# A change to a kernel

A Trainium2 kernel in raw Bass. Each change is traced through the code before it is run; then its result is given, and at the end why.

## The kernel

This version passes the check below.

~~~python
from contextlib import ExitStack
import concourse.bass as bass
from concourse import mybir
F32 = mybir.dt.float32
F32R = mybir.dt.float32r
I32 = mybir.dt.int32
ALU = mybir.AluOpType
ACT = mybir.ActivationFunctionType
P = 128
NF = 27
D = 128
B = 512
TILES = B // P
SLOTS = 32
QUADS = P // 4
ROWS = NF // 2
PAIRS = ROWS * NF
ONEHOT_ROWS = 1000
CHUNKS = 8
TP = ONEHOT_ROWS // CHUNKS
ONEHOT = [0, 1, 2, 5, 8, 16, 18, 20, 21]
GATHERED = [f for f in range(NF) if f not in ONEHOT]
SLOT_FEATURE = GATHERED + ONEHOT[::-1]
NG, NO = len(GATHERED), len(ONEHOT)
SHARED_TILES = 4
GROUPS = (NG + 4) // 4
QB = 4
TS = 120
IDS_PARTS = [range(0, 1), range(1, 2), range(2, 4), range(4, NO)]
RAW = 4
ONEHOT_CHUNKS = 12
SPLIT = 2
WARM_START = 6
ROW_TILES = 3
FILLS = QUADS // (2 * QB)
BESIDE = [
    ["turn.1.2", "turn.1.3", "turn.1.4", "spread.0 lower.0 turn.2.0"],
    ["upper.0", "fold.0 turn.2.1", "layer1.0 turn.2.2",
     "spread.1 lower.1 upper.1 layer2.0 turn.2.3 layer3.0 turn.2.4 fold.1"],
    ["layer1.1", "turn.3.0", "turn.3.1",
     "spread.2 lower.2 upper.2 layer2.1 turn.3.2 layer3.1 fold.2 layer1.2 turn.3.3 layer2.2 layer3.2 turn.3.4"],
    ["", "", "", "spread.3 lower.3 upper.3 warm.8 fold.3 layer1.3 layer2.3 layer3.3"],
]
def step_order():
    def turns(t):
        return [("turn", t, g) for g in range(GROUPS)] if t < TILES else []
    def layers(t):
        return [(name, t) for name in ("fold", "layer1", "layer2", "layer3")] if t >= 0 else []
    order = []
    first = turns(0)
    for o in range(NO):
        order.append(("lookup", o))
        if o >= NO - 1 - GROUPS and first:
            order.append(first.pop(0))
    order += first
    order += [("turn", 1, g) for g in range(2)]
    for t, beside in enumerate(BESIDE):
        for n, steps in enumerate(beside):
            order.append(("dots", t, n))
            for step in steps.split():
                name, *at = step.split(".")
                order.append((name, *(int(a) for a in at)))
    return order
def group_slots(t, g):
    return range(4 * g, min(4 * g + 4, NG if t < SHARED_TILES else NG + 1))
def samples_of(o):
    return SHARED_TILES * P if o == NO - 1 else B
def table_parts(o):
    return [slice(0, CHUNKS // 2), slice(CHUNKS // 2, CHUNKS)] if o == 0 else [slice(0, CHUNKS)]
def parts_through(o):
    return sum(len(table_parts(n)) for n in range(o + 1))
def fold_order():
    order = []
    for r in range(ROWS):
        for c in range(NF):
            order.append((14 + r, c) if c < 14 + r else (c - 13, r))
    return order
def dlrm_tower(nc, ids_pt, ids_oh, tables, dense_t, w1, b1, w2, b2, w3, out):
    N1, N2 = w1.shape[1], w2.shape[1]
    K1 = w1.shape[0]
    KT = (K1 + P - 1) // P
    KL = K1 - (KT - 1) * P
    ZL = PAIRS - (KT - 1) * P
    M1, M2 = N1 // P, N2 // P
    with ExitStack() as ctx:
        def sb(name, shape, dt=F32):
            return ctx.enter_context(nc.sbuf_tensor(name, shape, dt))
        def ps(name, shape):
            return ctx.enter_context(nc.psum_tensor(name, shape, F32))
        def sem(name):
            return ctx.enter_context(nc.semaphore(name))
        ident = sb("ident", [P, P])
        fold_mask = sb("fold_mask", [P, ROWS, ROWS], I32)
        first_row = sb("first_row", [P, 1])
        ids_sb = sb("ids_sb", [P, TILES * NF], I32)
        ids_row = sb("ids_row", [P, NO, B], I32)
        ids_rel = sb("ids_rel", [P, 2, B])
        rows = sb("rows", [P, ROW_TILES, NG + 1, D])
        table = sb("table", [P, RAW, CHUNKS, D])
        table_hi = sb("table_hi", [P, SPLIT, CHUNKS, D], F32R)
        table_lo = sb("table_lo", [P, SPLIT, CHUNKS, D], F32R)
        onehot = sb("onehot", [P, ONEHOT_CHUNKS, B], F32R)
        emb_t = sb("emb_t", [P, TILES, QUADS, 4, SLOTS])
        dots = sb("dots", [P, NF, QUADS])
        dots_t = sb("dots_t", [P, NF, SLOTS])
        fold = sb("fold", [P, ROWS, NF])
        feat_t = sb("feat_t", [P, KT, B])
        w1_sb = sb("w1_sb", [P, KT, N1])
        w2_sb = sb("w2_sb", [P, M1, N2])
        w3_sb = sb("w3_sb", [P, M2])
        b1_sb = sb("b1_sb", [P, M1])
        b2_sb = sb("b2_sb", [P, M2])
        h1 = sb("h1", [P, M1, P])
        h2 = sb("h2", [P, M2, P])
        y_sb = sb("y_sb", [1, B])
        emb_ps = ps("emb_ps", [P, 2, 512])
        dots_ps = ps("dots_ps", [P, 2, 2, 512])
        layer_ps = [ps("layer_v_ps", [P, 512]), ps("layer_s_ps", [P, 512])]
        y_ps = layer_ps[0][0:1, 0:P]
        ids_in = sem("ids_in")
        ids_row_in = [sem(f"ids_row{n}_in") for n in range(len(IDS_PARTS))]
        table_in = [[sem(f"table{o}_{part}_in") for part in range(len(table_parts(o)))] for o in range(NO)]
        ids_shifted = sem("ids_shifted")
        weights_in = sem("weights_in")
        hi_made = sem("hi_made")
        lo_made = sem("lo_made")
        rows_in = [[sem(f"rows{t}_{g}_in") for g in range(GROUPS)] for t in range(TILES)]
        consts_set = sem("consts_set")
        consts_made = sem("consts_made")
        pads_zeroed = sem("pads_zeroed")
        onehot_made = sem("onehot_made")
        onehot_used = sem("onehot_used")
        lookup_copied = sem("lookup_copied")
        rows_turned = sem("rows_turned")
        turn_copied = sem("turn_copied")
        dots_filled = sem("dots_filled")
        dots_copied_v = sem("dots_copied_v")
        dots_copied_s = sem("dots_copied_s")
        dots_turned = sem("dots_turned")
        fold_base = sem("fold_base")
        fold_made = sem("fold_made")
        fold_turned = sem("fold_turned")
        feat_copied = sem("feat_copied")
        h1_summed = sem("h1_summed")
        h1_done_v = sem("h1_done_v")
        h1_done_s = sem("h1_done_s")
        h2_summed = sem("h2_summed")
        h2_done_v = sem("h2_done_v")
        h2_done_s = sem("h2_done_s")
        y_summed = sem("y_summed")
        y_copied = sem("y_copied")
        y_out = sem("y_out")
        order = step_order()
        turn_use = {s[1:]: n for n, s in enumerate(s for s in order if s[0] == "turn")}
        def lookup_ps(o):
            return dots_ps[:, o // 2 % 2, o % 2, :]
        def fold_ps(t):
            return (emb_ps[:, 0, :], emb_ps[:, 1, :]) if t == TILES - 1 else layer_ps
        def h1_ps(t, n):
            if t == TILES - 1:
                return dots_ps[:, n // 2, n % 2, 0:P]
            return layer_ps[n % 2][:, n // 2 * P:(n // 2 + 1) * P]
        def h1_order(t):
            return list(range(M1)) if t == TILES - 1 else [*range(0, M1, 2), *range(1, M1, 2)]
        def h1_ready(t, n):
            own = h1_order(t).index(n if t == TILES - 1 else M1 - 2 + n % 2)
            return t * M1 + own + 1
        def dots_src(j, n):
            return (dots_ps[32 * j:32 * j + 32, n % 2, :, 0:QB * 4 * NF]
                    .rearrange("p k (q j g) -> p k q j g", q=QB, j=4)[:, :, :, j, :])
        def dots_dst(j, fill):
            quads = slice(fill * 2 * QB, (fill + 1) * 2 * QB)
            return dots[32 * j:32 * j + 32, :, quads].rearrange("p g (k q) -> p k q g", k=2)
        block = ctx.enter_context(nc.Block())
        def load_table(sp, o):
            src = tables[ONEHOT[o]].rearrange("(p c) d -> p c d", c=CHUNKS)
            for part, chunks in enumerate(table_parts(o)):
                arrived = table_in[o][part]
                sp.dma_start(table[0:TS, o % RAW, chunks, :], src[0:TS, chunks]).then_inc(arrived, 16)
                sp.dma_start(table[TS:TP, o % RAW, chunks, :], src[TS:TP, chunks]).then_inc(arrived, 16)
        def load_ids(sp, n):
            part = IDS_PARTS[n]
            sp.dma_start(ids_row[:, part.start:part.stop, :].rearrange("p o b -> p (o b)"),
                         ids_oh[part.start * B:part.stop * B].partition_broadcast(P)).then_inc(ids_row_in[n], 16)
        def load_weights(sp):
            sp.dma_start(w1_sb[:, 0:KT - 1, :],
                         w1[0:(KT - 1) * P, :].rearrange("(k p) n -> p k n", p=P)).then_inc(weights_in, 16)
            sp.dma_start(w1_sb[0:KL, KT - 1, :], w1[(KT - 1) * P:K1, :]).then_inc(weights_in, 16)
            sp.dma_start(w2_sb[:, :, :], w2.rearrange("(k p) n -> p k n", p=P)).then_inc(weights_in, 16)
            sp.dma_start(feat_t[ZL:KL, KT - 1, :], dense_t).then_inc(weights_in, 16)
            sp.dma_start(w3_sb[:, :], w3).then_inc(weights_in, 16)
            sp.dma_start(b1_sb[:, :], b1).then_inc(weights_in, 16)
            sp.dma_start(b2_sb[:, :], b2).then_inc(weights_in, 16)
        @block.sync
        def _(sp):
            sp.dma_start(ids_sb[:, :], ids_pt).then_inc(ids_in, 16)
            load_ids(sp, 0)
            load_table(sp, 0)
            load_ids(sp, 1)
            load_table(sp, 1)
            load_ids(sp, 2)
            load_table(sp, 2)
            load_table(sp, 3)
            load_ids(sp, 3)
            for o in range(RAW, NO):
                sp.wait_ge(lo_made, parts_through(o - RAW))
                load_table(sp, o)
                if o == RAW + 1:
                    load_weights(sp)
            sp.wait_ge(y_copied, TILES)
            sp.dma_start(out.rearrange("b o -> o b"), y_sb[:, :]).then_inc(y_out, 16)
            sp.wait_ge(y_out, 16)
        @block.gpsimd
        def _(pool):
            nc.gpsimd.memset(ident[:, :], 0.0).then_inc(consts_set, 1)
            nc.gpsimd.memset(fold_mask[:, :, :], 1).then_inc(consts_set, 1)
            nc.gpsimd.iota(first_row[:, :], [[0, 1]], base=0, channel_multiplier=-CHUNKS,
                           allow_small_or_imprecise_dtypes=True).then_inc(consts_made, 1)
            pool.wait_ge(consts_set, 2)
            nc.gpsimd.affine_select(out=ident[:, :], in_=ident[:, :], compare_op=ALU.not_equal, fill=1.0,
                                    base=0, pattern=[[-1, P]], channel_multiplier=1).then_inc(consts_made, 1)
            nc.gpsimd.affine_select(out=fold_mask[:, :, :], in_=fold_mask[:, :, :], compare_op=ALU.is_ge, fill=0.0,
                                    base=0, pattern=[[-1, ROWS], [1, ROWS]],
                                    channel_multiplier=0).then_inc(consts_made, 1)
            pool.wait_ge(ids_in, 16)
            for t in range(TILES):
                if t >= ROW_TILES:
                    pool.wait_ge(rows_turned, turn_use[t - ROW_TILES, GROUPS - 1] + 1)
                for g in range(GROUPS):
                    for slot in group_slots(t, g):
                        at = t * NF + SLOT_FEATURE[slot]
                        nc.gpsimd.indirect_dma_start(
                            rows[:, t % ROW_TILES, slot, :], None, tables[SLOT_FEATURE[slot]],
                            bass.IndirectOffsetOnAxis(ap=ids_sb[:, at:at + 1], axis=0)).then_inc(rows_in[t][g], 16)
        @block.tensor
        def _(pe):
            def warm_up(count):
                for _ in range(count):
                    nc.tensor.matmul(layer_ps[1][:, 0:P], ident[:, :], ident[:, :], start=True, stop=True)
            def lookup(o):
                if o >= 4:
                    pe.wait_ge(lookup_copied, o - 3)
                bank = lookup_ps(o)[:, 0:samples_of(o)]
                steps = [(part, c) for c in range(CHUNKS) for part in (table_hi, table_lo)]
                if o == 0:
                    steps = [(part, c) for half in table_parts(o) for part in (table_hi, table_lo)
                             for c in range(half.start, half.stop)]
                for n, (part, c) in enumerate(steps):
                    for i, chunks in enumerate(table_parts(o)):
                        if c == chunks.start:
                            pe.wait_ge(hi_made if part is table_hi else lo_made, parts_through(o - 1) + i + 1)
                    if part is table_hi:
                        pe.wait_ge(onehot_made, o * CHUNKS + c + 1)
                    mm = nc.tensor.matmul(bank, part[0:TP, o % SPLIT, c, :],
                                          onehot[0:TP, (o * CHUNKS + c) % ONEHOT_CHUNKS, 0:samples_of(o)],
                                          start=(n == 0), stop=(n == len(steps) - 1))
                    if part is table_lo:
                        mm.then_inc(onehot_used, 1)
            def turn(t, g):
                n = turn_use[t, g]
                if n >= 2:
                    pe.wait_ge(turn_copied, n - 1)
                bank = emb_ps[:, n % 2, :]
                pe.wait_ge(rows_in[t][g], 16 * len(group_slots(t, g)))
                for i, slot in enumerate(group_slots(t, g)):
                    mm = nc.tensor.transpose(bank[:, i * P:(i + 1) * P],
                                             rows[:, t % ROW_TILES, slot, :], ident[:, :])
                mm.then_inc(rows_turned, 1)
            def dots_fill(t, fill):
                n = t * FILLS + fill
                if fill == 0:
                    pe.wait_ge(lookup_copied, NO)
                    pe.wait_ge(turn_copied, turn_use[t, GROUPS - 1] + 1)
                if n >= 2:
                    pe.wait_ge(dots_copied_v, n - 1)
                    pe.wait_ge(dots_copied_s, n - 1)
                for q in range(2 * QB):
                    i = fill * 2 * QB + q
                    at = (q % QB) * 4 * NF
                    mm = nc.tensor.matmul(dots_ps[:, n % 2, q // QB, at:at + 4 * NF],
                                          emb_t[:, t, i, :, :].rearrange("d j s -> d (j s)"),
                                          emb_t[:, t, i, :, 0:NF],
                                          start=True, stop=True)
                mm.then_inc(dots_filled, 1)
            def turn_fold(t):
                pairs = fold[:, :, :].rearrange("p r c -> p (r c)")
                pe.wait_ge(fold_made, t + 1)
                if 1 <= t < TILES - 1:
                    pe.wait_ge(y_copied, t)
                for k in range(KT):
                    m = min(P, PAIRS - k * P)
                    at = 0 if k == KT - 1 else k * P
                    to = fold_ps(t)[k == KT - 1][0:m, at:at + P]
                    mm = nc.tensor.transpose(to, pairs[:, k * P:k * P + m], ident[:, :])
                mm.then_inc(fold_turned, 1)
            def layer1(t):
                if t == 0:
                    pe.wait_ge(weights_in, 16 * 7)
                pe.wait_ge(feat_copied, 2 * t + 2)
                for n in h1_order(t):
                    for k in range(KT):
                        rows_k = P if k < KT - 1 else KL
                        mm = nc.tensor.matmul(h1_ps(t, n), w1_sb[0:rows_k, k, n * P:(n + 1) * P],
                                              feat_t[0:rows_k, k, t * P:(t + 1) * P],
                                              start=(k == 0), stop=(k == KT - 1))
                    mm.then_inc(h1_summed, 1)
            def layer2(t):
                if t == TILES - 1:
                    pe.wait_ge(y_copied, t)
                ks = h1_order(t)
                for n in range(M2):
                    for k in ks:
                        if n == 0:
                            done = t * M1 // 2 + (k // 2 + 1 if t == TILES - 1 else M1 // 2)
                            pe.wait_ge((h1_done_v, h1_done_s)[k % 2], done)
                        mm = nc.tensor.matmul(layer_ps[n][:, 0:P], w2_sb[:, k, n * P:(n + 1) * P],
                                              h1[:, k, :], start=(k == ks[0]), stop=(k == ks[-1]))
                    mm.then_inc(h2_summed, 1)
            def layer3(t):
                for k in range(M2):
                    pe.wait_ge((h2_done_v, h2_done_s)[k], t + 1)
                    mm = nc.tensor.matmul(y_ps, w3_sb[:, k:k + 1], h2[:, k, :],
                                          start=(k == 0), stop=(k == M2 - 1))
                mm.then_inc(y_summed, 1)
            pe.wait_ge(consts_made, 3)
            warm_up(WARM_START)
            for step, *at in order:
                if step == "lookup":
                    lookup(*at)
                elif step == "turn":
                    turn(*at)
                elif step == "dots":
                    dots_fill(*at)
                elif step == "fold":
                    turn_fold(*at)
                elif step == "layer1":
                    layer1(*at)
                elif step == "layer2":
                    layer2(*at)
                elif step == "layer3":
                    layer3(*at)
                elif step == "warm":
                    warm_up(*at)
        @block.scalar
        def _(act):
            def split_table(o):
                if o >= SPLIT:
                    act.wait_ge(onehot_used, (o - SPLIT + 1) * CHUNKS)
                for part, chunks in enumerate(table_parts(o)):
                    act.wait_ge(table_in[o][part], 32)
                    nc.scalar.copy(table_hi[0:TP, o % SPLIT, chunks, :],
                                   table[0:TP, o % RAW, chunks, :]).then_inc(hi_made, 1)
            def shift_ids(o):
                act.wait_ge(ids_row_in[[o in part for part in IDS_PARTS].index(True)], 16)
                if o == 0:
                    act.wait_ge(consts_made, 3)
                if o >= 2:
                    act.wait_ge(onehot_made, (o - 1) * CHUNKS)
                n = samples_of(o)
                nc.scalar.activation(ids_rel[0:TP, o % 2, 0:n], ids_row[0:TP, o, 0:n], ACT.Identity,
                                     bias=first_row[0:TP, :]).then_inc(ids_shifted, 1)
            def copy_lookup(o):
                act.wait_ge(onehot_used, (o + 1) * CHUNKS)
                if o == 0:
                    act.wait_ge(pads_zeroed, 1)
                n = samples_of(o)
                nc.scalar.copy(emb_t[:, 0:n // P, :, :, NF - 1 - o].rearrange("d t i j -> d t j i"),
                               lookup_ps(o)[:, 0:n].rearrange("d (t j i) -> d t j i", j=4, i=QUADS)
                               ).then_inc(lookup_copied, 1)
            def copy_turned(t, g):
                use, n = turn_use[t, g], len(group_slots(t, g))
                act.wait_ge(rows_turned, use + 1)
                nc.scalar.copy(emb_t[:, t, :, :, 4 * g:4 * g + n].rearrange("d i j s -> d s j i"),
                               emb_ps[:, use % 2, 0:n * P].rearrange("d (s j i) -> d s j i", s=n, j=4)
                               ).then_inc(turn_copied, 1)
            def copy_dots(t, fill):
                n = t * FILLS + fill
                act.wait_ge(dots_filled, n + 1)
                if t >= 1 and fill == 0:
                    act.wait_ge(dots_turned, 2 * t)
                for j in (2, 3):
                    last = nc.scalar.copy(dots_dst(j, fill), dots_src(j, n))
                last.then_inc(dots_copied_s, 1)
            def lower(t):
                act.wait_ge(dots_turned, 2 * t + 1)
                if t >= 1:
                    act.wait_ge(fold_turned, t)
                nc.scalar.copy(fold[:, :, :], dots_t[:, NF - ROWS:NF, 0:NF]).then_inc(fold_base, 1)
            def copy_fold(t):
                act.wait_ge(fold_turned, t + 1)
                nc.scalar.copy(feat_t[0:ZL, KT - 1, t * P:(t + 1) * P], fold_ps(t)[1][0:ZL, 0:P]).then_inc(feat_copied, 1)
            def layer1(t):
                if t == 0:
                    act.wait_ge(weights_in, 16 * 7)
                else:
                    act.wait_ge(y_summed, t)
                for n in range(1, M1, 2):
                    act.wait_ge(h1_summed, h1_ready(t, n))
                    nc.scalar.activation(h1[:, n, :], h1_ps(t, n), ACT.Relu,
                                         bias=b1_sb[:, n:n + 1]).then_inc(h1_done_s, 1)
            def layer2(t):
                act.wait_ge(h2_summed, t * M2 + 2)
                nc.scalar.activation(h2[:, 1, :], layer_ps[1][:, 0:P], ACT.Relu,
                                     bias=b2_sb[:, 1:2]).then_inc(h2_done_s, 1)
            def layer3(t):
                act.wait_ge(y_summed, t + 1)
                nc.scalar.copy(y_sb[:, t * P:(t + 1) * P], y_ps).then_inc(y_copied, 1)
            for o in range(2):
                shift_ids(o)
                split_table(o)
            for step, *at in order:
                if step == "lookup":
                    copy_lookup(*at)
                    if at[0] + 2 < NO:
                        split_table(at[0] + 2)
                        shift_ids(at[0] + 2)
                elif step == "turn":
                    copy_turned(*at)
                elif step == "dots":
                    copy_dots(*at)
                elif step == "lower":
                    lower(*at)
                elif step == "fold":
                    copy_fold(*at)
                elif step == "layer1":
                    layer1(*at)
                elif step == "layer2":
                    layer2(*at)
                elif step == "layer3":
                    layer3(*at)
        @block.vector
        def _(dve):
            nc.vector.memset(emb_t[:, :, :, :, NF:SLOTS].rearrange("d t i j s -> d (t i j) s"), 0.0).then_inc(pads_zeroed, 1)
            def lower_part(o, part):
                chunks = table_parts(o)[part]
                dve.wait_ge(hi_made, parts_through(o - 1) + part + 1)
                nc.vector.tensor_tensor(table_lo[0:TP, o % SPLIT, chunks, :], table[0:TP, o % RAW, chunks, :],
                                        table_hi[0:TP, o % SPLIT, chunks, :].bitcast(F32),
                                        ALU.subtract).then_inc(lo_made, 1)
            def make_onehot(o, chunks):
                dve.wait_ge(ids_shifted, o + 1)
                for c in range(chunks.start, chunks.stop):
                    n = o * CHUNKS + c
                    if n >= ONEHOT_CHUNKS:
                        dve.wait_ge(onehot_used, n - ONEHOT_CHUNKS + 1)
                    cols = slice(0, samples_of(o))
                    nc.vector.tensor_single_scalar(onehot[0:TP, n % ONEHOT_CHUNKS, cols], ids_rel[0:TP, o % 2, cols],
                                                   float(c), op=ALU.is_equal).then_inc(onehot_made, 1)
            def copy_dots(t, fill):
                n = t * FILLS + fill
                dve.wait_ge(dots_filled, n + 1)
                if t >= 1 and fill == 0:
                    dve.wait_ge(dots_turned, 2 * t)
                for j in (0, 1):
                    last = nc.vector.tensor_copy(dots_dst(j, fill), dots_src(j, n))
                last.then_inc(dots_copied_v, 1)
            def spread(t):
                dve.wait_ge(dots_copied_v, (t + 1) * FILLS)
                dve.wait_ge(dots_copied_s, (t + 1) * FILLS)
                if t >= 1:
                    dve.wait_ge(fold_base, t)
                    dve.wait_ge(fold_made, t)
                for rows_of in (slice(NF - ROWS, NF), slice(0, ROWS)):
                    nc.vector.transpose(dots_t[:, rows_of, :].rearrange("p g s -> p (g s)"),
                                        dots[:, rows_of, :].rearrange("p g i -> p (g i)")
                                        ).then_inc(dots_turned, 1)
            def upper(t):
                dve.wait_ge(dots_turned, 2 * t + 2)
                dve.wait_ge(fold_base, t + 1)
                nc.vector.copy_predicated(fold[:, :, 14:NF], fold_mask[:, :, :],
                                          dots_t[:, 0:ROWS, 1:1 + ROWS]).then_inc(fold_made, 1)
            def copy_fold(t):
                cols = slice(t * P, (t + 1) * P)
                dve.wait_ge(fold_turned, t + 1)
                nc.vector.tensor_copy(feat_t[:, 0:KT - 1, cols],
                                      fold_ps(t)[0][:, 0:(KT - 1) * P].rearrange("p (k b) -> p k b", b=P)
                                      ).then_inc(feat_copied, 1)
            def layer1(t):
                if t == 0:
                    dve.wait_ge(weights_in, 16 * 7)
                else:
                    dve.wait_ge(y_summed, t)
                for n in range(0, M1, 2):
                    dve.wait_ge(h1_summed, h1_ready(t, n))
                    nc.vector.tensor_scalar(h1[:, n, :], h1_ps(t, n), b1_sb[:, n:n + 1], 0.0,
                                            ALU.add, ALU.max).then_inc(h1_done_v, 1)
            def layer2(t):
                dve.wait_ge(h2_summed, t * M2 + 1)
                nc.vector.tensor_scalar(h2[:, 0, :], layer_ps[0][:, 0:P], b2_sb[:, 0:1], 0.0,
                                        ALU.add, ALU.max).then_inc(h2_done_v, 1)
            for step, *at in order:
                if step == "lookup":
                    o = at[0]
                    for part, chunks in enumerate(table_parts(o)):
                        if o == 0:
                            make_onehot(o, chunks)
                            lower_part(o, part)
                        else:
                            lower_part(o, part)
                            make_onehot(o, chunks)
                elif step == "dots":
                    copy_dots(*at)
                elif step == "spread":
                    spread(*at)
                elif step == "upper":
                    upper(*at)
                elif step == "fold":
                    copy_fold(*at)
                elif step == "layer1":
                    layer1(*at)
                elif step == "layer2":
                    layer2(*at)
def kernel(**inputs):
    import numpy as np
    import concourse.bacc as bacc
    from concourse.bass_utils import run_bass_kernel_spmd as run
    nc = bacc.Bacc("TRN2", target_bir_lowering=False, num_devices=1)
    arrays = {}
    def given(name, a):
        a = np.ascontiguousarray(a)
        arrays["in_" + name] = a
        return nc.dram_tensor("in_" + name, a.shape, mybir.dt.from_np(a.dtype), kind="ExternalInput").ap()
    ids = np.asarray(inputs["ids"])
    w1 = np.asarray(inputs["W_top1"])
    pair = []
    for a, b in fold_order():
        hi, lo = max(SLOT_FEATURE[a], SLOT_FEATURE[b]), min(SLOT_FEATURE[a], SLOT_FEATURE[b])
        pair.append(hi * (hi - 1) // 2 + lo)
    order = pair + list(range(PAIRS, w1.shape[0]))
    args = [
        given("ids_pt", ids.reshape(TILES, P, NF).transpose(1, 0, 2).reshape(P, TILES * NF)),
        given("ids_oh", ids.T[ONEHOT].reshape(NO * B)),
        [given(f"tbl_{f}", inputs[f"tbl_{f}"]) for f in range(NF)],
        given("dense_t", np.asarray(inputs["dense_ctx"]).T),
        given("w1", w1[order]),
        given("b1", np.asarray(inputs["b_top1"]).reshape(-1, P).T),
        given("w2", inputs["W_top2"]),
        given("b2", np.asarray(inputs["b_top2"]).reshape(-1, P).T),
        given("w3", np.asarray(inputs["W_top3"]).reshape(-1, P).T),
    ]
    out = nc.dram_tensor("out_y", (B, 1), F32, kind="ExternalOutput").ap()
    dlrm_tower(nc, *args, out)
    r = run(nc, [arrays], core_ids=[0])
    return r.results[0]["out_y"]
~~~

## The check

Each version is built for the chip and then run in the instruction-level simulator with its race detector on. The run must end, and the outputs must be finite and agree with the reference within bounds. A version can fail by a data race, a semaphore race, a deadlock, NaN or inf, wrong values, a read of memory that it has not written, or a refusal by the build. The simulator fills memory that was never written with NaN and refuses most reads of bytes that still belong to an earlier tile.

## Change 1, to the kernel above

~~~diff
--- before.py
+++ after.py
@@ -36,10 +36,10 @@
 BESIDE = [
     ["turn.1.2", "turn.1.3", "turn.1.4", "spread.0 lower.0 turn.2.0"],
     ["upper.0", "fold.0 turn.2.1", "layer1.0 turn.2.2",
-     "spread.1 lower.1 upper.1 layer2.0 turn.2.3 layer3.0 turn.2.4 fold.1"],
+     "spread.1 lower.1 upper.1 layer2.0 turn.2.3 fold.1 layer3.0 turn.2.4"],
     ["layer1.1", "turn.3.0", "turn.3.1",
-     "spread.2 lower.2 upper.2 layer2.1 turn.3.2 layer3.1 fold.2 layer1.2 turn.3.3 layer2.2 layer3.2 turn.3.4"],
-    ["", "", "", "spread.3 lower.3 upper.3 warm.8 fold.3 layer1.3 layer2.3 layer3.3"],
+     "spread.2 lower.2 upper.2 layer2.1 turn.3.2 fold.2 layer3.1 layer1.2 turn.3.3 layer2.2 turn.3.4"],
+    ["layer3.2", "", "", "spread.3 lower.3 upper.3 warm.8 fold.3 layer1.3 layer2.3 layer3.3"],
 ]
 def step_order():
     def turns(t):
@@ -131,7 +131,7 @@
         onehot_made = sem("onehot_made")
         onehot_used = sem("onehot_used")
         lookup_copied = sem("lookup_copied")
-        rows_turned = sem("rows_turned")
+        turned = sem("turned")
         turn_copied = sem("turn_copied")
         dots_filled = sem("dots_filled")
         dots_copied_v = sem("dots_copied_v")
@@ -139,8 +139,7 @@
         dots_turned = sem("dots_turned")
         fold_base = sem("fold_base")
         fold_made = sem("fold_made")
-        fold_turned = sem("fold_turned")
-        feat_copied = sem("feat_copied")
+        last_fold_copied = sem("last_fold_copied")
         h1_summed = sem("h1_summed")
         h1_done_v = sem("h1_done_v")
         h1_done_s = sem("h1_done_s")
@@ -151,11 +150,16 @@
         y_copied = sem("y_copied")
         y_out = sem("y_out")
         order = step_order()
-        turn_use = {s[1:]: n for n, s in enumerate(s for s in order if s[0] == "turn")}
+        emb_use = {step: n for n, step in enumerate(s for s in order if s[0] in ("turn", "fold"))}
         def lookup_ps(o):
             return dots_ps[:, o // 2 % 2, o % 2, :]
-        def fold_ps(t):
-            return (emb_ps[:, 0, :], emb_ps[:, 1, :]) if t == TILES - 1 else layer_ps
+        def fold_ps(t, k):
+            n = emb_use["fold", t]
+            if t == TILES - 1 and k == KT - 1:
+                return emb_ps[:, (n + 1) % 2, 0:P]
+            return emb_ps[:, n % 2, k * P:(k + 1) * P]
+        def fold_ps_full(t):
+            return emb_ps[:, emb_use["fold", t] % 2, 0:(KT - 1) * P].rearrange("p (k b) -> p k b", b=P)
         def h1_ps(t, n):
             if t == TILES - 1:
                 return dots_ps[:, n // 2, n % 2, 0:P]
@@ -225,7 +229,7 @@
             pool.wait_ge(ids_in, 16)
             for t in range(TILES):
                 if t >= ROW_TILES:
-                    pool.wait_ge(rows_turned, turn_use[t - ROW_TILES, GROUPS - 1] + 1)
+                    pool.wait_ge(turned, emb_use["turn", t - ROW_TILES, GROUPS - 1] + 1)
                 for g in range(GROUPS):
                     for slot in group_slots(t, g):
                         at = t * NF + SLOT_FEATURE[slot]
@@ -257,7 +261,7 @@
                     if part is table_lo:
                         mm.then_inc(onehot_used, 1)
             def turn(t, g):
-                n = turn_use[t, g]
+                n = emb_use["turn", t, g]
                 if n >= 2:
                     pe.wait_ge(turn_copied, n - 1)
                 bank = emb_ps[:, n % 2, :]
@@ -265,12 +269,12 @@
                 for i, slot in enumerate(group_slots(t, g)):
                     mm = nc.tensor.transpose(bank[:, i * P:(i + 1) * P],
                                              rows[:, t % ROW_TILES, slot, :], ident[:, :])
-                mm.then_inc(rows_turned, 1)
+                mm.then_inc(turned, 1)
             def dots_fill(t, fill):
                 n = t * FILLS + fill
                 if fill == 0:
                     pe.wait_ge(lookup_copied, NO)
-                    pe.wait_ge(turn_copied, turn_use[t, GROUPS - 1] + 1)
+                    pe.wait_ge(turn_copied, emb_use["turn", t, GROUPS - 1] + 1)
                 if n >= 2:
                     pe.wait_ge(dots_copied_v, n - 1)
                     pe.wait_ge(dots_copied_s, n - 1)
@@ -285,18 +289,21 @@
             def turn_fold(t):
                 pairs = fold[:, :, :].rearrange("p r c -> p (r c)")
                 pe.wait_ge(fold_made, t + 1)
-                if 1 <= t < TILES - 1:
-                    pe.wait_ge(y_copied, t)
+                n = emb_use["fold", t]
+                pe.wait_ge(turn_copied, n if t == TILES - 1 else n - 1)
                 for k in range(KT):
                     m = min(P, PAIRS - k * P)
-                    at = 0 if k == KT - 1 else k * P
-                    to = fold_ps(t)[k == KT - 1][0:m, at:at + P]
-                    mm = nc.tensor.transpose(to, pairs[:, k * P:k * P + m], ident[:, :])
-                mm.then_inc(fold_turned, 1)
+                    mm = nc.tensor.transpose(fold_ps(t, k)[0:m, :], pairs[:, k * P:k * P + m], ident[:, :])
+                mm.then_inc(turned, 1)
             def layer1(t):
                 if t == 0:
                     pe.wait_ge(weights_in, 16 * 7)
-                pe.wait_ge(feat_copied, 2 * t + 2)
+                pe.wait_ge(turn_copied, emb_use["fold", t] + 1)
+                if t == TILES - 1:
+                    pe.wait_ge(last_fold_copied, 1)
+                elif t >= 1:
+                    pe.wait_ge(h2_done_s, t)
+                    pe.wait_ge(y_copied, t)
                 for n in h1_order(t):
                     for k in range(KT):
                         rows_k = P if k < KT - 1 else KL
@@ -368,8 +375,8 @@
                                lookup_ps(o)[:, 0:n].rearrange("d (t j i) -> d t j i", j=4, i=QUADS)
                                ).then_inc(lookup_copied, 1)
             def copy_turned(t, g):
-                use, n = turn_use[t, g], len(group_slots(t, g))
-                act.wait_ge(rows_turned, use + 1)
+                use, n = emb_use["turn", t, g], len(group_slots(t, g))
+                act.wait_ge(turned, use + 1)
                 nc.scalar.copy(emb_t[:, t, :, :, 4 * g:4 * g + n].rearrange("d i j s -> d s j i"),
                                emb_ps[:, use % 2, 0:n * P].rearrange("d (s j i) -> d s j i", s=n, j=4)
                                ).then_inc(turn_copied, 1)
@@ -384,11 +391,14 @@
             def lower(t):
                 act.wait_ge(dots_turned, 2 * t + 1)
                 if t >= 1:
-                    act.wait_ge(fold_turned, t)
+                    act.wait_ge(turned, emb_use["fold", t - 1] + 1)
                 nc.scalar.copy(fold[:, :, :], dots_t[:, NF - ROWS:NF, 0:NF]).then_inc(fold_base, 1)
             def copy_fold(t):
-                act.wait_ge(fold_turned, t + 1)
-                nc.scalar.copy(feat_t[0:ZL, KT - 1, t * P:(t + 1) * P], fold_ps(t)[1][0:ZL, 0:P]).then_inc(feat_copied, 1)
+                cols = slice(t * P, (t + 1) * P)
+                act.wait_ge(turned, emb_use["fold", t] + 1)
+                if t < TILES - 1:
+                    nc.scalar.copy(feat_t[:, 0:KT - 1, cols], fold_ps_full(t))
+                nc.scalar.copy(feat_t[0:ZL, KT - 1, cols], fold_ps(t, KT - 1)[0:ZL, :]).then_inc(turn_copied, 1)
             def layer1(t):
                 if t == 0:
                     act.wait_ge(weights_in, 16 * 7)
@@ -469,12 +479,10 @@
                 dve.wait_ge(fold_base, t + 1)
                 nc.vector.copy_predicated(fold[:, :, 14:NF], fold_mask[:, :, :],
                                           dots_t[:, 0:ROWS, 1:1 + ROWS]).then_inc(fold_made, 1)
-            def copy_fold(t):
-                cols = slice(t * P, (t + 1) * P)
-                dve.wait_ge(fold_turned, t + 1)
-                nc.vector.tensor_copy(feat_t[:, 0:KT - 1, cols],
-                                      fold_ps(t)[0][:, 0:(KT - 1) * P].rearrange("p (k b) -> p k b", b=P)
-                                      ).then_inc(feat_copied, 1)
+            def copy_last_fold(t):
+                dve.wait_ge(turned, emb_use["fold", t] + 1)
+                nc.vector.tensor_copy(feat_t[:, 0:KT - 1, t * P:(t + 1) * P],
+                                      fold_ps_full(t)).then_inc(last_fold_copied, 1)
             def layer1(t):
                 if t == 0:
                     dve.wait_ge(weights_in, 16 * 7)
@@ -504,8 +512,8 @@
                     spread(*at)
                 elif step == "upper":
                     upper(*at)
-                elif step == "fold":
-                    copy_fold(*at)
+                elif step == "fold" and at[0] == TILES - 1:
+                    copy_last_fold(*at)
                 elif step == "layer1":
                     layer1(*at)
                 elif step == "layer2":
~~~

### Trace

1. The diff, hunk by hunk.
- BESIDE: `fold.1` now precedes `layer3.0`, `fold.2` precedes `layer3.1`, and `layer3.2` moves behind dots(3,0).
- Semaphores: `rows_turned` and `fold_turned` merge into `turned`. `feat_copied` goes and `last_fold_copied` is new.
- `emb_use` numbers turns and folds together. `fold_ps` moves from `layer_ps` to `emb_ps`, and `fold_ps_full` is new.
- Pool: its wait uses `turned`.
- PE `turn`, `dots_fill`: renamed counts.
- PE `turn_fold`: waits on `turn_copied` instead of `y_copied`.
- PE `layer1`: waits on `turn_copied`, `last_fold_copied`, `h2_done_s`, `y_copied`.
- ACT: `copy_turned` and `lower` renamed. `copy_fold` makes both copies for t<3.
- DVE: only the last fold is copied, by `copy_last_fold`.

2. The numbering. GROUPS = 22//4 = 5. Turns 0.0 to 0.4 come after lookups 3 to 7 and are uses 0-4. Turns 1.0 and 1.1 are 5, 6. BESIDE then gives 1.2, 1.3, 1.4 = 7, 8, 9; 2.0 = 10; fold.0 = 11; 2.1 = 12; 2.2 = 13; 2.3 = 14; fold.1 = 15; 2.4 = 16; 3.0 = 17; 3.1 = 18; 3.2 = 19; fold.2 = 20; 3.3 = 21; 3.4 = 22; fold.3 = 23. Keys are `("turn", t, g)` and `("fold", t)`, and `emb_use["fold", t]` matches the second form. Every use makes one `mm.then_inc(turned, 1)` on PE and one `turn_copied` increment on ACT, both walking the same `order`. Value n+1 therefore means use n, and each semaphore has one incrementing engine.

3. Are any old names left? `turn_use` stood in pool, `turn`, `dots_fill` and `copy_turned`; all are replaced. `fold_turned` stood in `turn_fold`, `lower` and both `copy_fold` functions; all are replaced or removed. `feat_copied` and `rows_turned` have no remaining user. No name fails.

4. Shapes. ROWS = 13 and PAIRS = 351. `feat_t[ZL:KL, KT - 1, :]` implies the dense rows share the last chunk. For KT = 3, ZL = 95. A fold then takes 3*128 = 384 fp32 columns of a 512-column bank, within one bank. For fold.3, k = 0, 1 go to bank 23%2 = 1 and k = 2 to bank 24%2 = 0. `fold_ps_full` is [P, 2, 128], the shape of `feat_t[:, 0:KT - 1, cols]`. Transposes are fp32 to fp32 and none accumulates. ACT and DVE may both read PSUM. The operands are legal.

5. Can PE overwrite an `emb_ps` bank still being read? `turn` n waits `turn_copied` n-1, which covers use n-2, the last one in that bank. Turn 2.1 (n=12) waits 11, so use 10 is copied. Turn 2.2 (n=13) waits 12, which is fold.0's increment. fold.1 (n=15) waits 14, so use 13 is copied. Turn 2.4 (n=16) waits 15, so use 14 is copied. fold.3 writes both banks and waits `n` = 23, so uses 0-22 are copied. After fold.3 nothing writes `emb_ps`. Collisions by bank are excluded too: PE writes one bank while ACT may read only the other, and in fold.3 DVE reads bank 1 while ACT reads bank 0, both after `turned` 24.

6. ACT's first copy in `copy_fold` has no increment of its own:
`nc.scalar.copy(feat_t[:, 0:KT - 1, cols], fold_ps_full(t))`
followed by the copy with `.then_inc(turn_copied, 1)`. Does the second increment cover the first copy? The two read and write disjoint columns, so neither depends on the other. The Trainium skill's PSUM page calls the ScalarE queue strict FIFO, which lets the later copy's completion stand for the earlier one. The unchanged `copy_dots` relies on the same form, two ACT copies with one increment on `last`, and it is followed by PE writes to that bank, so the checker's model takes this as ordered.

7. Does PE `layer1` see all of feat_t? For t=0 it waits `turn_copied` 12, fold.0's increment, and `weights_in` 112 for rows ZL:KL. For t=1 it waits 16, for t=2 21. For t=3 it waits 24 for ACT's piece and `last_fold_copied` 1 for DVE's. All pieces are covered.

8. `layer_ps` lost the ordering that the old fold supplied. What does `layer1(1)` overwrite? Bank 0 was last read by ACT as y_ps (`y_copied` 1, now awaited) and before that by DVE layer2(0), whose `h2_done_v` PE awaited in layer3(0). Bank 1 was last read by ACT layer2(0): `pe.wait_ge(h2_done_s, t)` covers it. `layer1(2)` follows layer3.1 with value 2 in both waits. `layer1(0)` follows only warm-ups, written by PE itself. `layer1(3)` writes `dots_ps`. Its earlier readers are ordered through `fold_made` 4, after `spread(3)`, which waited for 16 of both dots_copied semaphores.

9. layer2 and layer3 in the same banks. `layer2(t)` starts with k=0 and `h1_done_v` full, so DVE is off bank 0; k=1 waits `h1_done_s`, before the n=1 group touches bank 1. y_ps of tile t-1 was cleared by layer1's `y_copied` wait, and for t=3 by layer2's own wait for 3.

10. Is `layer3.2` now too late for `warm.8`, which writes `layer_ps[1]`? layer3.2 sits after dots(3,0) and warm.8 after dots(3,3). PE waits `h2_done_s` 3 in layer3(2), so ACT's read of bank 1 is finished. Between layer2.2 and layer3.2 PE executes turn.3.4 and dots(3,0), neither in `layer_ps`. h2 is rewritten only by layer2(3), and h1 by layer1(3) after `y_summed` 3. Both remain behind layer3(2).

11. The `fold` buffer. `lower(1)` waits `turned` 12, meaning fold.0 transposed. `lower(2)` waits 16, `lower(3)` waits 21. DVE `upper` follows through `fold_base`. PE reads after `fold_made` t+1. No overwrite of live data is found.

12. Pool reuses row buffer 0 for tile 3 after `turned` >= 4+1 = 5. Uses 0-4 are exactly tile 0's turns, so folds do not inflate this count. `dots_fill` waits for 10, 17 and 23 on tiles 1 to 3, the increments of turns 1.4, 2.4 and 3.4.

13. Does the new order close a cycle? PE at fold.1 needs `fold_made` 2 from DVE upper.1, which needs `fold_base` 2 from ACT lower.1, which needs `dots_turned` 3 and `turned` 12. All are earlier in `order`. PE layer3.0 then needs `h2_done_s` 1, made by ACT before it copies turn 2.3 and fold.1. ACT's fold.1 copy needs `turned` 16, given by PE before layer3.0. PE layer1.1 needs `y_copied` 1 from ACT layer3.0, before dots(2,0) in ACT's order. At dots(3,0) ACT copies fill 12, then waits `y_summed` 3; PE has issued fill 12 and needs only `h2_done_v` and `h2_done_s` 3 from the earlier layer2.2. fold.3 needs 23 copies, all earlier. DVE's `copy_last_fold` needs `turned` 24, PE's last increment, and `layer1(3)` comes after it on every engine. Outside the lookups, every wait among PE, ACT and DVE points backwards in the shared order, or within one step along PE to ACT/DVE.

14. Weighing. No fault was found in counts, banks, shapes or order. The riskiest new access is PE `layer1(t)` writing `layer_ps` without the former fold in between; `pe.wait_ge(y_copied, t)` and `pe.wait_ge(h2_done_s, t)` close it. Second is the unsignalled ACT copy, closed by the ScalarE queue order. The forecast is that the version passes.

Verdict before the run: it passes the check (chance of passing: 93 in 100).

### Result

The version passed the check.

## Why change 1 passed

A near version failed with a data race:

~~~text
PsumBankConflict: PSUM bank conflict (core 0): Activation READ(layer_s_ps) and the earlier PE WRITE(layer_s_ps) both use PSUM bank 7, partitions 0-31, and nothing orders them: the earlier instruction is PE instruction #294 and engine Activation is only synchronized with PE instructions through #292.
Prior Instruction I-767 :  PE Matmult wait:S[h2_done_s]>=1 out=[dt.float32@layer_s_ps_set+384:[[512, 1], [1, 128]]] in=[dt.float32@h2_set+128:[[256, 128], [1, 128]], dt.float32@w3_sb_set+1:[[2, 128], [1, 1]]] start_tensor_calc=False stop_tensor_calc=True tile_size=(128, 32) tile_position=(0, 0)  update:S[y_summed]++1
[cut]
~~~

From that version to this one (the hunks that bear on the fault; 8 others are left out):

~~~diff
--- before.py
+++ after.py
@@ -117,5 +117,5 @@
         dots_ps = ps("dots_ps", [P, 2, 2, 512])
         layer_ps = [ps("layer_v_ps", [P, 512]), ps("layer_s_ps", [P, 512])]
-        y_ps = layer_ps[1][0:1, 3 * P:4 * P]
+        y_ps = layer_ps[0][0:1, 0:P]
         ids_in = sem("ids_in")
         ids_row_in = [sem(f"ids_row{n}_in") for n in range(len(IDS_PARTS))]
@@ -152,9 +151,14 @@
         y_out = sem("y_out")
         order = step_order()
-        turn_use = {s[1:]: n for n, s in enumerate(s for s in order if s[0] == "turn")}
+        emb_use = {step: n for n, step in enumerate(s for s in order if s[0] in ("turn", "fold"))}
         def lookup_ps(o):
             return dots_ps[:, o // 2 % 2, o % 2, :]
-        def fold_ps(t):
-            return (emb_ps[:, 0, :], emb_ps[:, 1, :]) if t == TILES - 1 else layer_ps
+        def fold_ps(t, k):
+            n = emb_use["fold", t]
+            if t == TILES - 1 and k == KT - 1:
+                return emb_ps[:, (n + 1) % 2, 0:P]
+            return emb_ps[:, n % 2, k * P:(k + 1) * P]
+        def fold_ps_full(t):
+            return emb_ps[:, emb_use["fold", t] % 2, 0:(KT - 1) * P].rearrange("p (k b) -> p k b", b=P)
         def h1_ps(t, n):
             if t == TILES - 1:
@@ -286,17 +290,19 @@
                 pairs = fold[:, :, :].rearrange("p r c -> p (r c)")
                 pe.wait_ge(fold_made, t + 1)
-                if 1 <= t < TILES - 1:
-                    pe.wait_ge(h2_done_v, t)
-                    pe.wait_ge(h2_done_s, t)
+                n = emb_use["fold", t]
+                pe.wait_ge(turn_copied, n if t == TILES - 1 else n - 1)
                 for k in range(KT):
                     m = min(P, PAIRS - k * P)
-                    at = 0 if k == KT - 1 else k * P
-                    to = fold_ps(t)[k == KT - 1][0:m, at:at + P]
-                    mm = nc.tensor.transpose(to, pairs[:, k * P:k * P + m], ident[:, :])
-                mm.then_inc(fold_turned, 1)
+                    mm = nc.tensor.transpose(fold_ps(t, k)[0:m, :], pairs[:, k * P:k * P + m], ident[:, :])
+                mm.then_inc(turned, 1)
             def layer1(t):
                 if t == 0:
                     pe.wait_ge(weights_in, 16 * 7)
-                pe.wait_ge(feat_copied, 2 * t + 2)
+                pe.wait_ge(turn_copied, emb_use["fold", t] + 1)
+                if t == TILES - 1:
+                    pe.wait_ge(last_fold_copied, 1)
+                elif t >= 1:
+                    pe.wait_ge(h2_done_s, t)
+                    pe.wait_ge(y_copied, t)
                 for n in h1_order(t):
                     for k in range(KT):
@@ -307,4 +313,6 @@
                     mm.then_inc(h1_summed, 1)
             def layer2(t):
+                if t == TILES - 1:
+                    pe.wait_ge(y_copied, t)
                 ks = h1_order(t)
                 for n in range(M2):
@@ -317,6 +325,4 @@
                     mm.then_inc(h2_summed, 1)
             def layer3(t):
-                if t >= 1:
-                    pe.wait_ge(y_copied, t)
                 for k in range(M2):
                     pe.wait_ge((h2_done_v, h2_done_s)[k], t + 1)
@@ -386,9 +392,12 @@
                 act.wait_ge(dots_turned, 2 * t + 1)
                 if t >= 1:
-                    act.wait_ge(fold_turned, t)
+                    act.wait_ge(turned, emb_use["fold", t - 1] + 1)
                 nc.scalar.copy(fold[:, :, :], dots_t[:, NF - ROWS:NF, 0:NF]).then_inc(fold_base, 1)
             def copy_fold(t):
-                act.wait_ge(fold_turned, t + 1)
-                nc.scalar.copy(feat_t[0:ZL, KT - 1, t * P:(t + 1) * P], fold_ps(t)[1][0:ZL, 0:P]).then_inc(feat_copied, 1)
+                cols = slice(t * P, (t + 1) * P)
+                act.wait_ge(turned, emb_use["fold", t] + 1)
+                if t < TILES - 1:
+                    nc.scalar.copy(feat_t[:, 0:KT - 1, cols], fold_ps_full(t))
+                nc.scalar.copy(feat_t[0:ZL, KT - 1, cols], fold_ps(t, KT - 1)[0:ZL, :]).then_inc(turn_copied, 1)
             def layer1(t):
                 if t == 0:
~~~

The easiest place to break is the early fold. `fold.1` now stands directly before `layer3.0`, so ACT may still be copying the fold while PE writes `y_ps`. `return emb_ps[:, n % 2, k * P:(k + 1) * P]` keeps it right: fold.1 is use 15 in `emb_ps`, and layer3 writes `layer_ps[0]`.

The near version still had `fold_ps(t)` return `layer_ps` for tile 1, and `y_ps = layer_ps[1][0:1, 3 * P:4 * P]`. Its message names PE #294, which waits `h2_done_s>=1`, as the write: tile 0's second layer3 matmul. ACT was synchronized only through #292, which fits fold.1's last transpose, two matmuls earlier. The reader is likely `copy_fold(1)` on `layer_ps[1]`. Disjoint columns do not help: the message and the Trainium skill's PSUM page both count the bank and partition quadrant.

Moving the folds also removes their ordering of `layer_ps`. `pe.wait_ge(h2_done_s, t)` and `pe.wait_ge(y_copied, t)` in layer1 supply it for tiles 1 and 2. Tile 3's fold was in `emb_ps` already, and its layer2 keeps the `pe.wait_ge(y_copied, t)` that the kernel above had. In `emb_ps`, `pe.wait_ge(turn_copied, n if t == TILES - 1 else n - 1)` protects the banks: 14 for fold.1, 23 for fold.3, which takes both. No chip run of either version is shown.

The trace in hindsight. The forecast was right. Steps 5 and 8 decided it: the shared numbering protects `emb_ps`, and the new layer1 waits protect `layer_ps`. One reason is false for tile 3: step 9 says that `layer2(t)` starts with `h1_done_v` full, but layer2(3) waits only for 7 of 8 at k=0. Nothing breaks, since layer1(3) sums in `dots_ps` and the `h2_done_v` wait in layer3(2) had already cleared DVE from bank 0. The recount gives fold.0, fold.1, fold.2 and fold.3 as uses 11, 15, 20 and 23, with PE waits of 10, 14, 19 and 23. Step 6 partly rested on a guess about the checker's model, taken from `copy_dots`; the pass settles that the checker accepts one increment behind two ACT copies here. Step 4 took KT = 3 from an inference, as the weight shape is not printed. The trace never stated the hazard of fold.1 beside layer3.0 in one bank, though its bank assignments exclude it.

To carry over. When a step is moved ahead of another on PE, check that the bank its result is still being copied from differs from the bank the next step writes, whatever the columns. When a buffer moves to other banks, check which new waits replace the ordering its old use gave.
